# A change to a kernel

A Trainium2 kernel in raw Bass. Each change is traced through the code before it is run; then its result is given, and at the end why.

## The inputs

The reference program's inputs, by name, type and shape:

~~~text
x: float32 [2, 512, 1024]
ctx_4096: float32 [2, 1024, 1024]
L0_attn_attn_qkvw: float32 [1024, 3072]
L0_attn_attn_qkvb: float32 [3072]
L0_attn_attn_ow: float32 [1024, 1024]
L0_attn_attn_ob: float32 [1024]
L0_xattn_x1_scale: float32 [1]
L0_xattn_x1_zp: float32 [1]
L0_xattn_x2_scale: float32 [1]
L0_xattn_x2_zp: float32 [1]
L0_ffn_W_base: float32 [1024, 1024]
L0_ffn_b_base: float32 [1024]
L0_ffn_W_router: float32 [8, 1024]
L0_ffn_A: float32 [8, 16, 1024]
L0_ffn_B: float32 [8, 1024, 16]
~~~

## The kernel

This version passes the check below. Parts that the changes do not touch are left out, as marked.

~~~python
import concourse.bass as bass
from concourse import mybir
from concourse.alu_op_type import AluOpType as ALU
from contextlib import ExitStack
def decoder_layer(nc, xT, x, wqkv, qkvb, ow, ob, ctx_in, scales, wbT, bb, art, bt, out):
    f32, f32r, bf16, u32 = mybir.dt.float32, mybir.dt.float32r, mybir.dt.bfloat16, mybir.dt.uint32
    ACT = mybir.ActivationFunctionType
    AX = mybir.AxisListType.X
    P = 128
    H = x.shape[1]
    TOK = x.shape[0]
    NB = ctx_in.shape[0]
    S = TOK // NB
    KT = H // P
    HD = 32
    HPG = P // HD
    G = H // P
    QT = S // P
    NS = HPG * QT
    UNITS = G * NB
    SM_SCALE = float(HD) ** -0.5
    NE = 8
    ER = art.shape[2] - NE
    R = ER // NE
    SCALING = 32.0 / R
    EPS = 1e-5
    QMAX = 255.0
    MAGIC = 1.5 * 2.0 ** 23
    PACK_HI2, PACK_LO, SHIFT = HD, 2 * HD, 3 * HD
    NT = TOK // P
    PACK_INC = 6 * 16
    es = ExitStack()
    with es:
        KB = 1024
        base = 16512
        def at(name, off, shape, dt):
            return nc.alloc_sbuf_tensor_at(name, shape, dt, offset=base + int(off * KB))
# ... lines 38 to 40 left out
        w_hi = at("w_hi", 64, [P, 3, KT, P], f32r)
        w_lo = at("w_lo", 76, [P, 3, KT, P], f32r)
        w_raw = at("w_raw", 88, [P, 3, KT, P], f32)
        q_hi = at("q_hi", 100, [P, S], f32r)
        q_lo = at("q_lo", 102, [P, S], f32r)
        k_hi = at("k_hi", 104, [P, S], f32r)
        k_lo = at("k_lo", 106, [P, S], f32r)
        qp = at("qp", 108, [P, 2, HPG, S], f32r)
        kp = at("kp", 124, [P, 2, HPG, S], f32r)
# ... lines 50 to 62 stand in the diff
        c_q = at("c_q", 204, [P, H], bf16)
        m_col = at("m_col", 206, [P, NS], f32)
        sc = at("sc", 206.0625, [P, 12], f32)
        consts = at("consts", 206.125, [P, 4], f32)
# ... lines 67 to 71 left out
        rt = at("rt", 206.59375, [P, 40], f32)
# ... lines 73 to 94 left out
        bt_raw = at("bt_raw", 100, [P, H], f32)
        xb = at("xb", 180, [P, 2, H], f32)
# ... lines 97 to 121 stand in the diff
        wq_in = [es.enter_context(nc.semaphore(f"wq_in{half}")) for half in range(2)]
        w_first = [es.enter_context(nc.semaphore(f"w_first{n}")) for n in (1, 2)]
        by_parity = {n: [es.enter_context(nc.semaphore(f"{n}_{q}")) for q in range(2)]
                     for n in ("a_in", "xr_in", "x2_in", "x2_out", "o_out")}
        packed = [es.enter_context(nc.semaphore(f"packed{j}")) for j in range(HPG)]
# ... lines 127 to 137 left out
        def stages(s):
            if not isinstance(s, int):
                return True, True, True
# ... lines 141 to 146 stand in the diff
        def bank(i, lo=0, hi=512):
            return banks[i][:, lo:hi]
        @block.sync
        def _(sp):
# ... lines 151 to 153 left out
            for half in range(2):
                ks = slice(half * KT // 2, (half + 1) * KT // 2)
                sp.dma_start(w_raw[:, 0, ks], wqkv[0, :, 0, ks]).then_inc(wq_in[half], 16)
                if half == 0:
# ... lines 158 to 164 stand in the diff
                sp.dma_start(sc[:, n:n + 1], scales[n].rearrange("(a n) -> a n", a=1).to_broadcast([P, 1])).then_inc(sem["const_in"], 16)
            for k in range(KT):
                load_x(1, k)
            sp.dma_start(ob_sb[:, :], ob.rearrange("(a n) -> a n", a=1).to_broadcast([P, H])).then_inc(sem["const_w"], 16)
# ... lines 169 to 175 left out
                    sp.wait_ge(sem["st_mm"], NS * (s - 2) + QT * (j + 1))
                for dst, row, src in parts:
                    sp.dma_start(dst[row:row + HD, par, j, :].bitcast(f32), src[rows, :].bitcast(f32)).then_inc(packed[j], 16)
            def load_ow(h, projected):
                sp.wait_ge(sem["proj_done"], projected)
                for k in range(KT):
                    sp.dma_start(big_raw[:, k, h * S:(h + 1) * S], ow[k * P:(k + 1) * P, h * S:(h + 1) * S]).then_inc(big_in[h][k], 16)
            def load_c2(b):
                sp.wait_ge(sem["c2_out"], 16 * KT * (b + 1))
                sp.dma_start(c2[:, b], c2_d[b * KT:(b + 1) * KT].rearrange("k p n -> p k n")).then_inc(c2_in[b], 16)
# ... lines 186 to 191 stand in the diff
                    if not isinstance(s, int) or s >= 1:
                        wait_alone(sp, sem["ctxq_ok"], s)
                    sp.dma_start(c_raw[:, :], ctx_tiles[bass.ds(s, 1)].rearrange("a p n -> (a p) n")).then_inc(sem["ctxq_in"], 16)
                if proj and par == 0 and (not isinstance(s, int) or s < UNITS - 2):
                    if isinstance(s, int) and s == 0:
                        sp.wait_ge(sem["wq_lo"], 2)
                    wait_alone(sp, sem["w_split"], 3 * (g + 1) - 1)
                    sp.dma_start(w_raw[:].rearrange("p a k c -> p (a k c)"), wq_v[bass.ds(g + 1, 1)].rearrange("a p n -> (a p) n")).then_inc(sem["w_in"], 16)
                if isinstance(s, int) and s == UNITS - 1:
# ... lines 201 to 211 stand in the diff
                    if 2 not in early:
                        pack(s, par, 2, "q")
                if maxima:
                    sp.wait_ge(sem["m_ok"], s)
                    for half in range(2):
                        sp.dma_start(qp[SHIFT + half:SHIFT + half + 1, 1 - par, :, :].rearrange("a j (t q) -> a (j t) q", q=P).bitcast(f32),
                                     m_row[:, half, :].bitcast(f32)).then_inc(sem["shift_in"], 16)
                if isinstance(s, int) and s == UNITS - 1:
                    sp.wait_ge(sem["proj_done"], 3 * UNITS)
# ... lines 221 to 253 left out
                sp.wait_ge(sem["ctx_ok"], UNITS - 1 + q)
                sp.dma_start(cx_raw[:, q, KT - 1, :], ctxs[:, 0:P]).then_inc(sem["cx7_in"], 16)
            for j in range(HPG):
                sp.wait_ge(packed[j], PACK_INC * UNITS)
            sp.wait_ge(sem["ctx_out"], 16 * (UNITS - 3))
            load_first_tile(0)
            load_c2(1)
# ... lines 261 to 270 stand in the diff
            load_residual(1, 1, 0)
# ... lines 272 to 294 left out
                    sp.wait_ge(sem["xb_ok"], n - 1)
# ... lines 296 to 310 left out
                wait_alone(sp, sem["o_ok"], n + 1)
# ... lines 312 to 334 left out
        def _(pe):
            def split_mm(dst, lhs, rhs, k, last_k, first=None):
                for n, (a, b) in enumerate(((0, 0), (0, 1), (1, 0))):
# ... lines 338 to 353 stand in the diff
                cols = slice(par * S, (par + 1) * S)
# ... lines 355 to 360 stand in the diff
                        mm = nc.tensor.transpose(bank(PROJ0, t * P, (t + 1) * P), vT[:, t * P:(t + 1) * P], ident[:, :])
                    mm.then_inc(sem["vt_mm"], 1)
                def project(n):
                    piece, k = n // KT, n % KT
                    dst = bank(PROJ1 if piece != 1 else PROJ0)
                    if first and piece == 0 and k in (0, KT // 2):
                        pe.wait_ge(sem["wq_lo"], 1 + 2 * k // KT)
                    elif k == 0:
                        pe.wait_ge(sem["w_split"], 3 * g + piece)
                        if piece == 0 and not first:
                            pe.wait_ge(sem["vT_ok"], s)
                        if piece == 1 and not first:
                            pe.wait_ge(sem["v_ok"], s)
                        if piece == 2:
                            pe.wait_ge(sem["lo_ok"], 2 * s + 1)
                    if isinstance(s, int) and s < NB and piece == 0:
                        pe.wait_ge(sem["x_lo_ok"], s * KT + k + 1)
                    mm = split_mm(dst, (w_hi[:, piece, k, :], w_lo[:, piece, k, :]),
                                  (big_hi[:, k, cols], big_lo[:, k, cols]), k, KT - 1)
                    if k == KT - 1:
                        mm.then_inc(sem["proj_done"], 1)
                def score(n):
# ... lines 383 to 409 stand in the diff
                        pe.wait_ge(sem["ctx_ok"], s - 2)
                    for t in range(QT):
                        pe.wait_ge(sem["exp_ok"], NS * (s - 1) - QT + t + 1)
                        for j in range(HPG):
                            mm = nc.tensor.matmul(banks[context_bank(s - 2)][j * HD:(j + 1) * HD, :], v_nat[:, par, t, j * HD:(j + 1) * HD],
                                                  probs[:, j, t, :], start=(t == 0), stop=(t == QT - 1), skip_group_check=True)
                    mm.then_inc(sem["pv_mm"], 1)
                def last_steps():
                    sums = 0
# ... lines 419 to 430 stand in the diff
                                    pe.wait_ge(c2_in[sums // (2 * KT)], 16)
                                if sums == 2 * KT:
                                    pe.wait_ge(sem["ctx_ok"], UNITS - 1)
                                column_sums(sums // (2 * KT), sums % (2 * KT))
                                sums += 1
                    if maxima:
# ... lines 437 to 440 left out
                if not proj:
                    last_steps()
                    return
                done = 0
# ... lines 445 to 459 stand in the diff
                h, k = n // KT, n % KT
                mm = nc.tensor.matmul(bank(2 - 2 * b + h), onesb[:, :], c2[:, b, k, h * 512:(h + 1) * 512],
# ... lines 462 to 468 stand in the diff
                    pe.wait_ge(sem["cx_lo_ok"], n + 1)
# ... lines 470 to 473 left out
                elif not isinstance(n, int) or n >= 1:
                    pe.wait_ge(sem["r1_ok"], n)
                for k in range(KT):
                    if isinstance(n, int) and n < 2 and h == 0 and k == KT - 1:
# ... lines 478 to 485 stand in the diff
                                  (big_hi[:, k, h * 512:(h + 1) * 512], big_lo[:, k, h * 512:(h + 1) * 512]), k, KT - 1)
                mm.then_inc(sem["a_mm" if h else "a_half"], 1)
            def transpose_c1(m):
# ... lines 489 to 492 left out
                for k in range(KT):
                    mm = nc.tensor.transpose(c1p[:, k * P:(k + 1) * P], c1[:, k * P:(k + 1) * P], identb[:, :])
# ... lines 495 to 531 left out
                    pe.wait_ge(sem["hw_ok"], n)
# ... lines 533 to 539 left out
                        pe.wait_ge(sem["r3_ok"], n - 1)
# ... lines 541 to 552 left out
                pe.wait_ge(sem["hw_ok"], n + 1)
                if not isinstance(n, int) or n >= 1:
                    pe.wait_ge(sem["hwtlo_ok"], n)
# ... lines 556 to 559 left out
                nc.tensor.transpose(banks[5][:, 0:P], hw[:, :], ident[:, :]).then_inc(sem["hwt_mm"], 1)
            def experts(n, par, halves=(0, 1)):
                pe.wait_ge(sem["hwtlo_ok"], n + 1)
# ... lines 563 to 567 left out
                mm.then_inc(sem["c_mm" if h else "c_half"], 1)
# ... lines 569 to 589 left out
        def _(act):
            def split_x(b, ks):
                cols = slice(b * S, (b + 1) * S)
                for k in ks:
# ... lines 594 to 600 stand in the diff
                nc.scalar.activation(big_hi[:, k, cols], big_raw[:, k, cols], ACT.Identity).then_inc(sem["ow_hi"], 1)
# ... lines 602 to 631 stand in the diff
                    if prev:
                        wait_alone(act, sem["vt_mm"], s)
                    nc.scalar.activation(vT[:, :], bank(PROJ1), ACT.Identity,
                                         bias=bias[:, bass.ds(g, 1), 2:3].rearrange("p a b -> p (a b)")).then_inc(sem["vT_ok"], 1)
# ... lines 636 to 646 left out
                act.wait_ge(sem["st_mm"], NS * (UNITS - 1 + q))
# ... lines 648 to 739 left out
                act.wait_ge(sem["nm3"], n + 1)
                if not more:
                    nc.scalar.activation(r3[:, par, 0:512], r3[:, par, 0:512], ACT.Identity, scale=mv[:, 0, 2:3], bias=mv[:, 0, 3:4]).then_inc(sem["o_first"], 1)
                    return
                nc.scalar.activation(r3[:, par, :], r3[:, par, :], ACT.Identity, scale=mv[:, 0, 2:3], bias=mv[:, 0, 3:4]).then_inc(sem["o_ok"], 1)
# ... lines 745 to 752 left out
        def _(pool):
            def split_w(g_next, piece, done):
                if done is None:
                    pool.wait_ge(w_first[piece - 1], 16)
                else:
# ... lines 758 to 792 stand in the diff
                if proj:
                    wait_alone(pool, sem["ctxq_in"], 16 * (s + 1))
# ... lines 795 to 809 stand in the diff
            def residual(par, i):
                pool.wait_ge(by_parity["xr_in"][par], 16 * (i + 1))
                nc.gpsimd.tensor_tensor(xres[:, par, :], xres[:, par, :], ob_sb[:, :], ALU.add).then_inc(sem["xr_ok"], 1)
# ... lines 813 to 857 left out
                    pool.wait_ge(sem["r3_ok"], n - 1)
                nc.gpsimd.tensor_tensor(xb[:, par, :], x2s[:, par, :], bb_sb[:, :], ALU.add).then_inc(sem["xb_ok"], 1)
# ... lines 860 to 868 left out
        @block.vector
# ... lines 870 to 877 stand in the diff
                    if b == 0 and k in (0, 2):
                        split_wq(k // 2)
# ... lines 880 to 914 stand in the diff
                def low(piece):
                    dve.wait_ge(sem["hi_ok"], 2 * s + piece + 1)
                    hi, lo = ((q_hi, q_lo), (k_hi, k_lo))[piece]
                    nc.vector.scalar_tensor_tensor(lo[:, :], bank(PROJ1 if piece == 0 else PROJ0),
                                                   bias[:, bass.ds(g, 1), piece:piece + 1].rearrange("p a b -> p (a b)"),
                                                   hi[:, :].bitcast(f32), ALU.add, ALU.subtract).then_inc(sem["lo_ok"], 1)
# ... lines 921 to 925 left out
                def round_context():
                    dve.wait_ge(sem["ctxq_2"], s + 1)
                    nc.vector.tensor_scalar(c_q[:, :], c_raw[:, :], MAGIC, consts[:, 2:3], ALU.add, ALU.subtract).then_inc(sem["ctxq_ok"], 1)
                if maxima:
                    dve.wait_ge(sem["vt_mm"], s)
# ... lines 931 to 956 stand in the diff
                        dve.wait_ge(sem["shift_in"], 32 * (s - 1))
# ... lines 958 to 965 stand in the diff
            step(3, 1, 1)
# ... lines 967 to 972 left out
            def column_correction(b):
                dve.wait_ge(sem["cs_mm"], b + 1)
                for h in range(2):
                    last = nc.vector.tensor_scalar(corr[:, b, h * 512:(h + 1) * 512], bank(2 - 2 * b + h), sc[:, 9:10], sc[:, 5:6], ALU.mult, ALU.mult)
# ... lines 977 to 980 left out
            def split_last_group(q):
                dve.wait_ge(sem["cx7_hi"], q + 1)
                nc.vector.tensor_tensor(cx_lo[q][:, KT - 1, :], cx_raw[:, q, KT - 1, :], cx_hi[q][:, KT - 1, :].bitcast(f32), ALU.subtract).then_inc(sem["cx7_lo"], 1)
# ... lines 984 to 990 stand in the diff
            split_last_group(0)
# ... lines 992 to 1031 left out
                    dve.wait_ge(sem["c_mm"], n - 1)
# ... lines 1033 to 1035 left out
            def route(n):
# ... lines 1037 to 1040 left out
                nc.vector.max_index(ridx[:, :], rt[:, 0:8], logits).then_inc(sem["rv2"], 1)
                nc.vector.tensor_scalar(rt[:, 16:17], rt[:, 0:1], -1.0, None, ALU.mult).then_inc(sem["rv3"], 1)
# ... lines 1043 to 1060 stand in the diff
                    dve.wait_ge(sem["hwt_mm"], n)
                nc.vector.tensor_tensor(hw[:, :].rearrange("p (e r) -> p e r", r=R), banks[4][:, 0:ER].rearrange("p (e r) -> p e r", r=R),
                                        rt[:, 24:32].unsqueeze(2).to_broadcast([P, NE, R]), ALU.mult).then_inc(sem["hw_ok"], 1)
            def split_hw(n):
                dve.wait_ge(sem["hwt_mm"], n + 1)
                if not isinstance(n, int) or n >= 1:
                    dve.wait_ge(sem["c_mm"], n)
                nc.vector.tensor_copy(hwT_hi[:, :], banks[5][:, 0:P]).then_inc(sem["hwthi_ok"], 1)
                dve.wait_ge(sem["hwthi_ok"], n + 1)
                nc.vector.tensor_tensor(hwT_lo[:, :], banks[5][:, 0:P], hwT_hi[:, :].bitcast(f32), ALU.subtract).then_inc(sem["hwtlo_ok"], 1)
# ... lines 1071 to 1113 left out
            nc.vector.tensor_scalar(sc[:, 11:12], sc[:, 9:10], sc[:, 10:11], float(H), ALU.mult, ALU.mult).then_inc(sem["sc_ok"], 1)
            dve.wait_ge(sem["sc_ok"], 5)
# ... lines 1116 to 1137 left out
                    dve.wait_ge(sem["c_mm"], n + 1)
                dve.wait_ge(sem["xb_ok"], n + 1)
# ... lines 1140 to 1145 left out
                    last.then_inc(sem["r3_ok"], 1)
                    dve.wait_ge(sem["r3_ok"], n + 1)
                if not isinstance(n, int) or n >= 1:
                    dve.wait_ge(sem["o_ok"], n)
# ... lines 1150 to 1155 left out
                    dve.wait_ge(sem["c_mm" if h else "c_half"], n + 1 if h else 1)
                    nc.vector.tensor_tensor(r3[:, par, cols], bank(2 * par + h), xb[:, par, cols], ALU.add).then_inc(sem["r3_ok" if h else "r3_half"], 1)
                    dve.wait_ge(sem["r3_ok" if h else "r3_half"], n + 1 if h else 1)
                    last = nc.vector.bn_stats(st[:, 0, h, :], r3[:, par, cols])
                last.then_inc(sem["st3"], 1)
                aggregate(0, n + 1, "st3", "mv3", "ve3")
                minus_mean(0, n + 1, "rstd3", "nm3")
                dve.wait_ge(sem["nm3"], n + 1)
                nc.vector.tensor_scalar(r3[:, par, 512:1024], r3[:, par, 512:1024], mv[:, 0, 2:3], mv[:, 0, 3:4], ALU.mult, ALU.add).then_inc(sem["o_second"], 1)
# ... lines 1165 to 1175 left out
def kernel(x, ctx_4096, L0_attn_attn_qkvw, L0_attn_attn_qkvb, L0_attn_attn_ow, L0_attn_attn_ob,
# ... lines 1177 to 1181 left out
    P = 128
    B, S, H = x.shape
# ... lines 1184 to 1198 left out
    E, R, _ = L0_ffn_A.shape
# ... lines 1200 to 1208 left out
~~~

## The check

Each version is built for the chip and then run in the instruction-level simulator with its race detector on. The run must end, and the outputs must be finite and agree with the reference within bounds. A version can fail by a data race, a semaphore race, a deadlock, NaN or inf, wrong values, a read of memory that it has not written, or a refusal by the build. The simulator fills memory that was never written with NaN and refuses most reads of bytes that still belong to an earlier tile.

## Change 1, to the kernel above

~~~diff
--- before.py
+++ after.py
@@ -50,13 +50,14 @@
         probs = at("probs", 140, [P, HPG, QT, S], f32)
         v_nat = at("v_nat", 172, [P, 2, QT, P], f32)
         vT = at("vT", 176, [P, S], f32)
-        psumk = at("psumk", 178, [P, HPG, S], f32)
-        recip = at("recip", 186, [P, S], f32)
+        l_col = at("l_col", 178, [P, 2, NS], f32)
+        r_col = at("r_col", 178.125, [P, NS], f32)
+        r_row = at("r_row", 178.25, [NS, P], f32)
+        r_all = at("r_all", 186, [P, S], f32)
         ctxs = at("ctxs", 188, [P, S], f32)
         ident = at("ident", 190, [P, P], f32)
         identb = at("identb", 190.5, [P, P], bf16)
         m_row = at("m_row", 190.75, [NS, 2, P], f32r)
-        ones = at("ones", 191.75, [P, HD], f32)
         bias = at("bias", 191.875, [P, G, 3], f32)
         c_raw = at("c_raw", 192, [P, H], f32)
         ob_sb = at("ob_sb", 200, [P, H], f32)
@@ -97,25 +98,32 @@
         x2s = at("x2s", 192, [P, 2, H], f32)
         bb_sb = at("bb_sb", 200, [P, H], f32)
         banks = [es.enter_context(nc.psum_tensor(f"bank{i}", [P, 512], f32)) for i in range(8)]
-        PROJ0, PROJ1, MAX0, ST0, CTX, LSUM = 0, 1, 2, 4, 6, 7
+        PROJ0, PROJ1, ST0, CTX = 0, 1, 4, 6
+        MAX = (2, 3, 7)
         def rows_bank(s):
-            return PROJ1 if isinstance(s, int) and s == UNITS else LSUM
+            return PROJ1 if isinstance(s, int) and s == UNITS else PROJ0
+        def recip_bank(s):
+            if isinstance(s, int) and s >= UNITS:
+                return PROJ1 if s == UNITS else MAX[2]
+            return CTX
         def context_bank(u):
             return PROJ0 if isinstance(u, int) and u == UNITS - 2 else CTX
         ctx_d = nc.dram_tensor("ctx_scratch", [H, TOK], f32).ap()
         c2_d = nc.dram_tensor("c2_scratch", [NB * KT, P, H], bf16).ap()
         x2_d = nc.dram_tensor("x2_scratch", [TOK, H], f32).ap()
+        r_d = nc.dram_tensor("r_scratch", [NS, P], f32).ap()
+        r_heads = r_d.rearrange("(j t) q -> j (t q)", t=QT)
         ctx_v = ctx_d.rearrange("(k p) t -> p k t", p=P)
         ctx_tiles = ctx_in.rearrange("b (k p) n -> (b k) p n", p=P)
-        names = """x_hi_ok x_lo_ok wq_hi wq_lo const_in w_in w_hi_ok w_split proj_done hi_ok lo_ok vT_ok vt_mm v_ok
-        max_mm rowmax m_mm m_hi_ok m_ok shift_in st_mm exp_ok pool_sum psum_ok pv_mm l_mm recip_ok ctx_ok
+        names = """x_hi_ok x_lo_ok wq_hi wq_lo bias_in const_in w_in w_hi_ok w_split proj_done hi_ok lo_ok vT_ok vt_mm v_ok
+        max_mm rowmax m_mm m_hi_ok m_ok shift_in st_mm exp_ok sum_ok pv_mm r_ok r_mm r_row_ok r_out r_in ctx_ok
         ctx_out const_ok idb_ok ctxq_in ctxq_1 ctxq_2 ctxq_ok c2_out ow_hi ow_lo wb_in const_w
         cs_mm corr_ok sc_ok
         cx_hi_ok cx_lo_ok cx7_in cx7_hi cx7_lo xr_ok a_half a_mm r1_half r1_ok st1 mv1 ve1 rstd1 nm1 x1_ok qp1 qp2 c1_ok tr_mm c1T_ok
         rs_mm b_mm k1 kc_ok x1c_ok t_ok r2_ok st2 mv2 ve2 rstd2 nm2 x2_ok
         bt_in bt_hi_ok bt_ok art_in wb_hi wb_lo_even wb_lo_odd xt_mm xt_ok xthi_ok xtlo_ok h_mm rv1 rv2 rv3 re_ok
-        rw1 rw2 rw3 rw4 rw5 comb_ok hw_ok hwt_mm hwthi_ok hwtlo_ok c_mm c_half xb_ok r3_ok st3 mv3 ve3 rstd3 nm3
-        o_ok o_first o_second r3_half passed minus_ok""".split()
+        rw1 weights comb_ok hw_ok hwt_mm hwthi_ok hwtlo_ok c_mm c_half xb_ok r3_ok st3 mv3 ve3 rstd3 nm3
+        o_ok o_first o_second r3_half passed plus_ok scale_q w_scaled""".split()
         sem = {n: es.enter_context(nc.semaphore(n)) for n in names}
         big_in = [[es.enter_context(nc.semaphore(f"big_in{b}_{k}")) for k in range(KT)] for b in range(NB)]
         c2_in = [es.enter_context(nc.semaphore(f"c2_in{b}")) for b in range(NB)]
@@ -141,6 +149,8 @@
             return s < UNITS, 1 <= s <= UNITS, s >= 2
         def divides(s):
             return not isinstance(s, int) or s >= 3
+        def score_slot(n):
+            return 2 + (38 * n + 14) // 15
         def wait_alone(eng, semaphore, value):
             eng.wait_ge(semaphore, value)
             eng.sem_inc(sem["passed"], 1)
@@ -158,7 +168,7 @@
                     load_x(0, 0)
             for k in range(1, KT):
                 load_x(0, k)
-            sp.dma_start(bias[:, :, :], qkvb).then_inc(sem["const_in"], 16)
+            sp.dma_start(bias[:, :, :], qkvb).then_inc(sem["bias_in"], 16)
             for n in (1, 2):
                 sp.dma_start(w_raw[:, n], wqkv[0, :, n]).then_inc(w_first[n - 1], 16)
             for n in range(4):
@@ -186,6 +196,17 @@
             def store_context(u, q, gu):
                 wait_alone(sp, sem["ctx_ok"], u + 1)
                 sp.dma_start(ctx_d[bass.ds(gu * P, P), q * S:(q + 1) * S], ctxs[:, :]).then_inc(sem["ctx_out"], 16)
+            def store_recip(u):
+                wait_alone(sp, sem["r_row_ok"], u + 1)
+                if not isinstance(u, int) or u >= 1:
+                    wait_alone(sp, sem["r_in"], 16 * HPG * u)
+                sp.dma_start(r_d, r_row[:, :]).then_inc(sem["r_out"], 16)
+            def spread_recip(u):
+                wait_alone(sp, sem["r_out"], 16 * (u + 1))
+                if not isinstance(u, int) or u >= 1:
+                    wait_alone(sp, sem["ctx_ok"], u)
+                for j in range(HPG):
+                    sp.dma_start(r_all[j * HD:(j + 1) * HD, :], r_heads[j:j + 1, :].to_broadcast([HD, S])).then_inc(sem["r_in"], 16)
             def step(s, par, g):
                 proj, maxima, finish = stages(s)
                 if proj:
@@ -201,11 +222,16 @@
                     load_ow(0, 3 * s)
                 if divides(s) and (not isinstance(s, int) or s < UNITS):
                     store_context(s - 3, 1 - par, g - 2 + par)
+                if finish:
+                    store_recip(s - 2)
                 if proj:
                     sp.wait_ge(sem["lo_ok"], 2 * s + 1)
                     early = range(HPG if isinstance(s, int) and s < 2 else 2)
                     for j in early:
                         pack(s, par, j, "q")
+                if finish:
+                    spread_recip(s - 2)
+                if proj:
                     sp.wait_ge(sem["lo_ok"], 2 * s + 2)
                     pack(s, par, 0, "k")
                     pack(s, par, 1, "k")
@@ -261,10 +287,11 @@
             store_context(UNITS - 3, 1, G - 2)
             load_last_group(0)
             store_context(UNITS - 2, 0, G - 1)
+            store_recip(UNITS - 1)
+            spread_recip(UNITS - 1)
             load_ow(1, 3 * UNITS)
             sp.wait_ge(sem["ctx_out"], 16 * (UNITS - 2))
             load_first_tile(1)
-            sp.wait_ge(sem["l_mm"], UNITS)
             load_residual(0, 0, 0)
             load_last_group(1)
             store_context(UNITS - 1, 1, G - 1)
@@ -338,16 +365,6 @@
                     mm = nc.tensor.matmul(dst, lhs[a], rhs[b], start=(k == 0 and n == 0) if first is None else False,
                                           stop=(k == last_k and n == 2))
                 return mm
-            def row_sums(u):
-                pe.wait_ge(sem["psum_ok"], HPG * (u + 1))
-                if not isinstance(u, int) or u + 2 <= UNITS:
-                    pe.wait_ge(sem["m_ok"], u + 2)
-                if isinstance(u, int) and u >= UNITS - 2:
-                    pe.wait_ge(sem["recip_ok"], u)
-                for j in range(HPG):
-                    mm = nc.tensor.matmul(banks[LSUM][j * HD:(j + 1) * HD, :], ones[:, :], psumk[:, j, :],
-                                          start=True, stop=True, skip_group_check=True)
-                mm.then_inc(sem["l_mm"], 1)
             def step(s, par, g):
                 proj, maxima, finish = stages(s)
                 first = isinstance(s, int) and s == 0
@@ -355,6 +372,8 @@
                 def transpose_v():
                     pe.wait_ge(sem["vT_ok"], s)
                     pe.wait_ge(sem["lo_ok"], 2 * s)
+                    if not isinstance(s, int) or s >= 2:
+                        pe.wait_ge(sem["m_ok"], s - 1)
                     if isinstance(s, int) and s == 1:
                         pe.wait_ge(sem["const_ok"], 1)
                     for t in range(QT):
@@ -383,27 +402,35 @@
                     j, t = n // QT, n % QT
                     if t == 0:
                         pe.wait_ge(packed[j], PACK_INC * s)
-                    if n >= 2:
-                        pe.wait_ge(sem["rowmax"], NS * (s - 1) + n - 1)
-                    nc.tensor.matmul(bank(MAX0 + n % 2), qp[0:SHIFT, 1 - par, j, t * P:(t + 1) * P],
+                    if n >= 3:
+                        pe.wait_ge(sem["sum_ok"], NS * (s - 1) + n - 2)
+                    elif n == 0 and (not isinstance(s, int) or s >= 2):
+                        pe.wait_ge(sem["sum_ok"], NS * (s - 1))
+                    nc.tensor.matmul(bank(MAX[n % 3]), qp[0:SHIFT, 1 - par, j, t * P:(t + 1) * P],
                                      kp[0:SHIFT, 1 - par, j, :], start=True, stop=True).then_inc(sem["max_mm"], 1)
                 def maxima_to_rows():
                     pe.wait_ge(sem["rowmax"], NS * s)
-                    if not isinstance(s, int) or 3 <= s < UNITS:
-                        pe.wait_ge(sem["recip_ok"], s - 2)
+                    if proj:
+                        pe.wait_ge(sem["lo_ok"], 2 * s + 2)
                     nc.tensor.transpose(banks[rows_bank(s)][0:NS, 0:P], m_col[:, :], ident[:, :]).then_inc(sem["m_mm"], 1)
+                def recip_to_rows():
+                    pe.wait_ge(sem["r_ok"], s - 1)
+                    if divides(s):
+                        pe.wait_ge(sem["ctx_ok"], s - 2)
+                    nc.tensor.transpose(banks[recip_bank(s)][0:NS, P:2 * P], r_col[:, :], ident[:, :]).then_inc(sem["r_mm"], 1)
                 def score_t(n):
                     j, t = n // QT, n % QT
                     if n == 0:
                         pe.wait_ge(sem["shift_in"], 32 * (s - 1))
                         if isinstance(s, int) and s == 2:
-                            pe.wait_ge(sem["minus_ok"], 1)
+                            pe.wait_ge(sem["plus_ok"], 1)
                     if n >= 2:
                         pe.wait_ge(sem["exp_ok"], NS * (s - 2) + n - 1)
                     nc.tensor.matmul(bank(ST0 + n % 2), kp[0:SHIFT + 2, par, j, t * P:(t + 1) * P],
                                      qp[0:SHIFT + 2, par, j, :], start=True, stop=True).then_inc(sem["st_mm"], 1)
                 def context():
                     pe.wait_ge(sem["v_ok"], s - 1)
+                    pe.wait_ge(sem["r_row_ok"], s - 1)
                     if isinstance(s, int) and s == UNITS:
                         pe.wait_ge(sem["v_ok"], s)
                     elif divides(s):
@@ -419,12 +446,10 @@
                     for n in range(NS):
                         if maxima:
                             score(n)
-                            if n == 1:
-                                row_sums(s - 3)
+                        if n == 2:
+                            recip_to_rows()
                         score_t(n)
                         if not maxima:
-                            if n == 4:
-                                row_sums(s - 3)
                             until = (n + 1) * 8 // 5 if n < 10 else 2 * KT + (n - 9) * 2 * KT // 6
                             while sums < until:
                                 if sums % (2 * KT) == 0:
@@ -445,15 +470,15 @@
                 for q in range(3 * NS):
                     if proj and q % 2 == 0:
                         project(q // 2)
-                    if maxima and done < NS and 15 * (q - FIRST_SCORE) >= 32 * done:
+                    if maxima and done < NS and q == score_slot(done):
                         score(done)
                         done += 1
                     if maxima and q == 3 * NS - 3:
                         maxima_to_rows()
                     if finish and q % 3 == 2:
                         score_t(q // 3)
-                    if divides(s) and q == 4:
-                        row_sums(s - 3)
+                    if finish and q == 6:
+                        recip_to_rows()
                 if finish:
                     context()
             def column_sums(b, n):
@@ -462,7 +487,6 @@
                                       start=(k == 0), stop=(k == KT - 1))
                 if n == 2 * KT - 1:
                     mm.then_inc(sem["cs_mm"], 1)
-            FIRST_SCORE = 11
             steps_of(pe, step)
             def out_project(n, par, h):
                 if h == 0:
@@ -478,8 +502,6 @@
                         pe.wait_ge(sem["cx7_lo"], n + 1)
                     if isinstance(n, int) and n == 0:
                         pe.wait_ge(sem["ow_lo"], h * KT + k + 1)
-                    if isinstance(n, int) and n == 0 and h == 0 and k == 5:
-                        row_sums(UNITS - 1)
                     if h and k == KT // 2 and (not isinstance(n, int) or n >= 1):
                         transpose_c1(n - 1)
                     mm = split_mm(bank(h), (cx_hi[par][:, k, :], cx_lo[par][:, k, :]),
@@ -594,7 +616,7 @@
                     act.wait_ge(big_in[b][k], 16)
                     nc.scalar.activation(big_hi[:, k, cols], big_raw[:, k, cols], ACT.Identity).then_inc(sem["x_hi_ok"], 1)
             split_x(0, range(KT))
-            act.wait_ge(sem["const_in"], 16 * 5)
+            act.wait_ge(sem["scale_q"], 1)
             def round_ow(h, k):
                 cols = slice(h * S, (h + 1) * S)
                 act.wait_ge(big_in[h][k], 32)
@@ -602,30 +624,39 @@
             def step(s, par, g):
                 proj, maxima, finish = stages(s)
                 prev = not isinstance(s, int) or s >= 1
-                for i in range(NS):
+                def exp_scores(i):
                     j, t = i // QT, i % QT
-                    if finish:
-                        act.wait_ge(sem["st_mm"], NS * (s - 2) + i + 1)
-                        if t == 0 and (not isinstance(s, int) or s >= 3):
-                            if j == 0:
-                                act.wait_ge(sem["pv_mm"], s - 2)
-                            act.wait_ge(sem["psum_ok"], HPG * (s - 3) + j + 1)
-                        nc.scalar.activation(probs[:, j, t, :], bank(ST0 + i % 2), ACT.Exp, scale=SM_SCALE).then_inc(sem["exp_ok"], 1)
-                    if proj and i in (4, 10):
-                        piece = 0 if i == 4 else 1
-                        wait_alone(act, sem["proj_done"], 3 * s + piece + 1)
-                        if prev:
-                            for h in range(HPG):
-                                wait_alone(act, packed[h], PACK_INC * s)
-                        nc.scalar.activation((q_hi, k_hi)[piece][:, :], bank(PROJ1 if piece == 0 else PROJ0), ACT.Identity,
-                                             bias=bias[:, bass.ds(g, 1), piece:piece + 1].rearrange("p a b -> p (a b)")).then_inc(sem["hi_ok"], 1)
-                    if isinstance(s, int) and s == 0 and i in (4, 10):
-                        split_x(1, range(5) if i == 4 else range(5, KT))
-                    if isinstance(s, int) and s == UNITS - 1 and i >= NS - KT:
-                        round_ow(0, i - (NS - KT))
-                    if isinstance(s, int) and s == UNITS + 1 and i == 6:
+                    act.wait_ge(sem["st_mm"], NS * (s - 2) + i + 1)
+                    if i == 0 and (not isinstance(s, int) or s >= 3):
+                        act.wait_ge(sem["pv_mm"], s - 2)
+                    nc.scalar.activation(probs[:, j, t, :], bank(ST0 + i % 2), ACT.Exp).then_inc(sem["exp_ok"], 1)
+                def exp_sum(n):
+                    act.wait_ge(sem["rowmax"], NS * (s - 1) + n + 1)
+                    nc.scalar.activation(bank(MAX[n % 3]), bank(MAX[n % 3]), ACT.Exp, bias=m_col[:, n:n + 1],
+                                         accum_out=l_col[:, 1 - par, n:n + 1]).then_inc(sem["sum_ok"], 1)
+                def round_piece(piece):
+                    wait_alone(act, sem["proj_done"], 3 * s + piece + 1)
+                    if prev:
+                        for h in range(HPG):
+                            wait_alone(act, packed[h], PACK_INC * s)
+                    nc.scalar.activation((q_hi, k_hi)[piece][:, :], bank(PROJ1 if piece == 0 else PROJ0), ACT.Identity,
+                                         bias=bias[:, bass.ds(g, 1), piece:piece + 1].rearrange("p a b -> p (a b)")).then_inc(sem["hi_ok"], 1)
+                done = 0
+                for q in range(3, 3 * NS + 3):
+                    if finish and q % 3 == 0:
+                        exp_scores(q // 3 - 1)
+                    if maxima and done < NS and q == (score_slot(done) + 3 if proj else 3 * done + 3):
+                        exp_sum(done)
+                        done += 1
+                    if proj and q in (16, 33):
+                        round_piece(0 if q == 16 else 1)
+                    if isinstance(s, int) and s == 0 and q in (16, 33):
+                        split_x(1, range(5) if q == 16 else range(5, KT))
+                    if isinstance(s, int) and s == UNITS - 1 and q % 3 == 0 and q // 3 > NS - KT:
+                        round_ow(0, q // 3 - 1 - (NS - KT))
+                    if isinstance(s, int) and s == UNITS + 1 and q == 21:
                         split_first_tile(0)
-                    if isinstance(s, int) and s == UNITS + 1 and i == 12:
+                    if isinstance(s, int) and s == UNITS + 1 and q == 39:
                         split_last_group(0)
                 if proj:
                     act.wait_ge(sem["proj_done"], 3 * s + 3)
@@ -758,35 +789,23 @@
                     pool.wait_ge(sem["w_in"], 16 * g_next)
                 if done is not None:
                     wait_alone(pool, sem["proj_done"], done)
+                if piece == 0:
+                    nc.gpsimd.tensor_scalar(w_raw[:, 0], w_raw[:, 0], SM_SCALE, 0.0, ALU.mult, ALU.add).then_inc(sem["w_scaled"], 1)
+                    wait_alone(pool, sem["w_scaled"], g_next)
                 nc.gpsimd.tensor_scalar(w_hi[:, piece], w_raw[:, piece], 1.0, 0.0, ALU.mult, ALU.add).then_inc(sem["w_hi_ok"], 1)
                 pool.wait_ge(sem["w_hi_ok"], 3 * g_next + piece)
                 nc.gpsimd.tensor_tensor(w_lo[:, piece], w_raw[:, piece], w_hi[:, piece].bitcast(f32), ALU.subtract).then_inc(sem["w_split"], 1)
-            for half in range(2):
-                ks = slice(half * KT // 2, (half + 1) * KT // 2)
-                pool.wait_ge(wq_in[half], 16)
-                nc.gpsimd.tensor_scalar(w_hi[:, 0, ks], w_raw[:, 0, ks], 1.0, 0.0, ALU.mult, ALU.add).then_inc(sem["wq_hi"], 1)
             nc.gpsimd.memset(ident[:, :], 0.0).then_inc(sem["idb_ok"], 1)
-            nc.gpsimd.memset(ones[:, :], 1.0).then_inc(sem["idb_ok"], 1)
             nc.gpsimd.memset(onesb[:, :], 1.0).then_inc(sem["idb_ok"], 1)
             nc.gpsimd.memset(consts[:, 0:1], -0.5).then_inc(sem["idb_ok"], 1)
             nc.gpsimd.iota(iota[:, :], [[1, NE]], channel_multiplier=0, allow_small_or_imprecise_dtypes=True).then_inc(sem["idb_ok"], 1)
-            pool.wait_ge(sem["idb_ok"], 5)
+            pool.wait_ge(sem["idb_ok"], 4)
             nc.gpsimd.affine_select(out=ident[:, :], in_=ident[:, :], compare_op=ALU.not_equal, fill=1.0,
                                     base=0, pattern=[[-1, P]], channel_multiplier=1).then_inc(sem["idb_ok"], 1)
-            pool.wait_ge(sem["idb_ok"], 6)
+            pool.wait_ge(sem["idb_ok"], 5)
             nc.gpsimd.tensor_copy(identb[:, :], ident[:, :]).then_inc(sem["const_ok"], 1)
             split_w(0, 1, None)
             split_w(0, 2, None)
-            def add_keys(s, j):
-                u = s - 2
-                pool.wait_ge(sem["exp_ok"], NS * u + QT * (j + 1))
-                if j == 0 and (not isinstance(s, int) or s >= 3):
-                    pool.wait_ge(sem["l_mm"], s - 2)
-                nc.gpsimd.tensor_tensor(psumk[:, j, :], probs[:, j, 0, :], probs[:, j, 1, :], ALU.add).then_inc(sem["pool_sum"], 1)
-                pool.wait_ge(sem["pool_sum"], 2 * HPG * u + 2 * j + 1)
-                nc.gpsimd.tensor_tensor(psumk[:, j, :], psumk[:, j, :], probs[:, j, 2, :], ALU.add).then_inc(sem["pool_sum"], 1)
-                pool.wait_ge(sem["pool_sum"], 2 * HPG * u + 2 * j + 2)
-                nc.gpsimd.tensor_tensor(psumk[:, j, :], psumk[:, j, :], probs[:, j, 3, :], ALU.add).then_inc(sem["psum_ok"], 1)
             def step(s, par, g):
                 proj, maxima, finish = stages(s)
                 split = proj and par == 1 and (not isinstance(s, int) or s < UNITS - 1)
@@ -795,15 +814,8 @@
                     if isinstance(s, int) and s == 0:
                         pool.wait_ge(sem["sc_ok"], 3)
                     nc.gpsimd.tensor_scalar(c_raw[:, :], c_raw[:, :], sc[:, 6:7], sc[:, 3:4], ALU.mult, ALU.add).then_inc(sem["ctxq_1"], 1)
-                if finish:
-                    add_keys(s, 0)
                 if split:
                     split_w(g + 1, 0, 3 * s + 1)
-                if finish:
-                    add_keys(s, 1)
-                    add_keys(s, 2)
-                    add_keys(s, 3)
-                if split:
                     split_w(g + 1, 1, 3 * s + 2)
                     split_w(g + 1, 2, 3 * s + 3)
             steps_of(pool, step)
@@ -870,8 +882,11 @@
         def _(dve):
             def split_wq(half):
                 ks = slice(half * KT // 2, (half + 1) * KT // 2)
+                dve.wait_ge(wq_in[half], 16)
+                nc.vector.tensor_scalar(w_hi[:, 0, ks], w_raw[:, 0, ks], SM_SCALE, None, ALU.mult).then_inc(sem["wq_hi"], 1)
                 dve.wait_ge(sem["wq_hi"], half + 1)
-                nc.vector.tensor_tensor(w_lo[:, 0, ks], w_raw[:, 0, ks], w_hi[:, 0, ks].bitcast(f32), ALU.subtract).then_inc(sem["wq_lo"], 1)
+                nc.vector.scalar_tensor_tensor(w_lo[:, 0, ks], w_raw[:, 0, ks], SM_SCALE, w_hi[:, 0, ks].bitcast(f32),
+                                               ALU.mult, ALU.subtract).then_inc(sem["wq_lo"], 1)
             def split_x(b, ks):
                 cols = slice(b * S, (b + 1) * S)
                 for k in ks:
@@ -880,35 +895,45 @@
                     dve.wait_ge(sem["x_hi_ok"], b * KT + k + 1)
                     nc.vector.tensor_tensor(big_lo[:, k, cols], big_raw[:, k, cols], big_hi[:, k, cols].bitcast(f32), ALU.subtract).then_inc(sem["x_lo_ok"], 1)
             split_x(0, range(KT))
-            dve.wait_ge(sem["const_in"], 16 * 5)
-            nc.vector.reciprocal(sc[:, 4:5], sc[:, 0:1])
-            nc.vector.reciprocal(sc[:, 6:7], sc[:, 2:3])
-            nc.vector.tensor_scalar(sc[:, 5:6], sc[:, 0:1], sc[:, 2:3], None, ALU.mult)
-            nc.vector.tensor_scalar(sc[:, 7:8], sc[:, 1:2], 0.0, QMAX, ALU.max, ALU.min)
-            nc.vector.tensor_scalar(sc[:, 8:9], sc[:, 3:4], 0.0, QMAX, ALU.max, ALU.min).then_inc(sem["sc_ok"], 1)
-            dve.wait_ge(sem["sc_ok"], 1)
-            nc.vector.tensor_scalar(sc[:, 7:9], sc[:, 7:9], MAGIC, -MAGIC, ALU.add, ALU.add).then_inc(sem["sc_ok"], 1)
-            dve.wait_ge(sem["sc_ok"], 2)
-            nc.vector.tensor_tensor(sc[:, 9:10], sc[:, 7:8], sc[:, 1:2], ALU.subtract)
-            nc.vector.tensor_tensor(sc[:, 10:11], sc[:, 8:9], sc[:, 3:4], ALU.subtract).then_inc(sem["sc_ok"], 1)
-            dve.wait_ge(sem["sc_ok"], 3)
-            for n in range(2):
-                last = nc.vector.tensor_scalar(consts[:, 1 + n:2 + n], sc[:, 7 + n:8 + n], MAGIC, None, ALU.add)
-            last.then_inc(sem["sc_ok"], 1)
-            dve.wait_ge(sem["sc_ok"], 4)
+            dve.wait_ge(sem["bias_in"], 16)
+            nc.vector.tensor_scalar(bias[:, :, 0], bias[:, :, 0], SM_SCALE, None, ALU.mult).then_inc(sem["scale_q"], 1)
+            def quant_constants():
+                dve.wait_ge(sem["const_in"], 16 * 4)
+                nc.vector.reciprocal(sc[:, 4:5], sc[:, 0:1])
+                nc.vector.reciprocal(sc[:, 6:7], sc[:, 2:3])
+                nc.vector.tensor_scalar(sc[:, 5:6], sc[:, 0:1], sc[:, 2:3], None, ALU.mult)
+                nc.vector.tensor_scalar(sc[:, 7:8], sc[:, 1:2], 0.0, QMAX, ALU.max, ALU.min)
+                nc.vector.tensor_scalar(sc[:, 8:9], sc[:, 3:4], 0.0, QMAX, ALU.max, ALU.min).then_inc(sem["sc_ok"], 1)
+                dve.wait_ge(sem["sc_ok"], 1)
+                nc.vector.tensor_scalar(sc[:, 7:9], sc[:, 7:9], MAGIC, -MAGIC, ALU.add, ALU.add).then_inc(sem["sc_ok"], 1)
+                dve.wait_ge(sem["sc_ok"], 2)
+                nc.vector.tensor_tensor(sc[:, 9:10], sc[:, 7:8], sc[:, 1:2], ALU.subtract)
+                nc.vector.tensor_tensor(sc[:, 10:11], sc[:, 8:9], sc[:, 3:4], ALU.subtract).then_inc(sem["sc_ok"], 1)
+                dve.wait_ge(sem["sc_ok"], 3)
+                for n in range(2):
+                    last = nc.vector.tensor_scalar(consts[:, 1 + n:2 + n], sc[:, 7 + n:8 + n], MAGIC, None, ALU.add)
+                last.then_inc(sem["sc_ok"], 1)
+                dve.wait_ge(sem["sc_ok"], 4)
             def split_ow(h, k):
                 cols = slice(h * S, (h + 1) * S)
                 dve.wait_ge(sem["ow_hi"], h * KT + k + 1)
                 nc.vector.tensor_tensor(big_lo[:, k, cols], big_raw[:, k, cols], big_hi[:, k, cols].bitcast(f32), ALU.subtract).then_inc(sem["ow_lo"], 1)
             def divide(u):
-                if not isinstance(u, int) or u >= 1:
-                    dve.wait_ge(sem["ctx_ok"], u)
-                dve.wait_ge(sem["l_mm"], u + 1)
-                nc.vector.reciprocal(recip[:, :], bank(LSUM)).then_inc(sem["recip_ok"], 1)
-                dve.wait_ge(sem["recip_ok"], u + 1)
+                dve.wait_ge(sem["r_in"], 16 * HPG * (u + 1))
+                dve.wait_ge(sem["pv_mm"], u + 1)
                 if not isinstance(u, int) or u >= 1:
                     dve.wait_ge(sem["ctx_out"], 16 * u)
-                nc.vector.tensor_tensor(ctxs[:, :], bank(context_bank(u)), recip[:, :], ALU.mult).then_inc(sem["ctx_ok"], 1)
+                nc.vector.tensor_tensor(ctxs[:, :], bank(context_bank(u)), r_all[:, :], ALU.mult).then_inc(sem["ctx_ok"], 1)
+            def invert_sums(u, q):
+                dve.wait_ge(sem["sum_ok"], NS * (u + 1))
+                if not isinstance(u, int) or u >= 1:
+                    dve.wait_ge(sem["r_mm"], u)
+                nc.vector.reciprocal(r_col[:, :], l_col[:, q]).then_inc(sem["r_ok"], 1)
+            def copy_recip(u):
+                dve.wait_ge(sem["r_mm"], u + 1)
+                if not isinstance(u, int) or u >= 1:
+                    dve.wait_ge(sem["r_out"], 16 * u)
+                nc.vector.tensor_copy(r_row[:, :], banks[recip_bank(u + 2)][0:NS, P:2 * P]).then_inc(sem["r_row_ok"], 1)
             def step(s, par, g):
                 proj, maxima, finish = stages(s)
                 begin = isinstance(s, int) and s == 0
@@ -931,26 +956,31 @@
                     if not isinstance(s, int) or s >= 3:
                         dve.wait_ge(sem["pv_mm"], s - 2)
                     nc.vector.tensor_copy(v_nat[:, 1 - par].rearrange("p t c -> p (t c)"), bank(PROJ0)).then_inc(sem["v_ok"], 1)
-                if divides(s) and proj:
+                if divides(s):
                     divide(s - 3)
+                if finish:
+                    invert_sums(s - 2, par)
                 for n in range(NS):
                     if maxima:
                         dve.wait_ge(sem["max_mm"], NS * (s - 1) + n + 1)
                         if n == 0 and (not isinstance(s, int) or s >= 2):
                             dve.wait_ge(sem["m_mm"], s - 1)
-                        nc.vector.reduce_max(m_col[:, n:n + 1], bank(MAX0 + n % 2), AX).then_inc(sem["rowmax"], 1)
-                    if proj and n in (3, 10):
-                        low(0 if n == 3 else 1)
+                        nc.vector.reduce_max(m_col[:, n:n + 1], bank(MAX[n % 3]), AX, negate=True).then_inc(sem["rowmax"], 1)
+                    if finish and n == 2:
+                        copy_recip(s - 2)
+                    if proj and n in (5, 11):
+                        low(0 if n == 5 else 1)
                     if proj and n == 8 and not begin:
                         clip_context()
-                    if begin and n in (3, 10):
-                        split_x(1, range(4) if n == 3 else range(4, KT))
-                    if proj and n == 12 and not begin:
+                    if begin and n in (5, 11):
+                        split_x(1, range(4) if n == 5 else range(4, KT))
+                    if proj and n == 13 and not begin:
                         round_context()
                 if begin:
+                    quant_constants()
                     clip_context()
                     round_context()
-                    nc.vector.memset(kp[SHIFT:SHIFT + 2, :, :, :].bitcast(f32), -1.0).then_inc(sem["minus_ok"], 1)
+                    nc.vector.memset(kp[SHIFT:SHIFT + 2, :, :, :].bitcast(f32), 1.0).then_inc(sem["plus_ok"], 1)
                 if maxima:
                     dve.wait_ge(sem["m_mm"], s)
                     if not isinstance(s, int) or s >= 2:
@@ -958,8 +988,6 @@
                     nc.vector.tensor_copy(m_row[:, 0, :], banks[rows_bank(s)][0:NS, 0:P]).then_inc(sem["m_hi_ok"], 1)
                     dve.wait_ge(sem["m_hi_ok"], s)
                     nc.vector.tensor_tensor(m_row[:, 1, :], banks[rows_bank(s)][0:NS, 0:P], m_row[:, 0, :].bitcast(f32), ALU.subtract).then_inc(sem["m_ok"], 1)
-                if not proj:
-                    divide(s - 3)
             step(0, 0, 0)
             step(1, 1, 0)
             step(2, 0, 1)
@@ -984,7 +1012,9 @@
             for k in range(2):
                 split_ow(0, k)
             divide(UNITS - 2)
+            invert_sums(UNITS - 1, 1)
             column_correction(0)
+            copy_recip(UNITS - 1)
             for k in range(2, KT):
                 split_ow(0, k)
             split_first_tile(0)
@@ -1043,18 +1073,18 @@
                 dve.wait_ge(sem["rv2"], n + 1)
                 nc.vector.tensor_copy(rt[:, 21:23], ridx[:, 0:2]).then_inc(sem["rw1"], 1)
                 dve.wait_ge(sem["re_ok"], n + 1)
-                nc.vector.tensor_tensor(rt[:, 17:18], rt[:, 8:9], rt[:, 9:10], ALU.add).then_inc(sem["rw2"], 1)
-                dve.wait_ge(sem["rw2"], n + 1)
-                nc.vector.reciprocal(rt[:, 18:19], rt[:, 17:18]).then_inc(sem["rw3"], 1)
-                dve.wait_ge(sem["rw3"], n + 1)
-                nc.vector.tensor_scalar(rt[:, 19:21], rt[:, 8:10], rt[:, 18:19], SCALING, ALU.mult, ALU.mult).then_inc(sem["rw4"], 1)
-                dve.wait_ge(sem["rw4"], n + 1)
+                nc.vector.tensor_tensor(rt[:, 17:18], rt[:, 8:9], rt[:, 9:10], ALU.add).then_inc(sem["weights"], 1)
+                dve.wait_ge(sem["weights"], 4 * n + 1)
+                nc.vector.reciprocal(rt[:, 18:19], rt[:, 17:18]).then_inc(sem["weights"], 1)
+                dve.wait_ge(sem["weights"], 4 * n + 2)
+                nc.vector.tensor_scalar(rt[:, 19:21], rt[:, 8:10], rt[:, 18:19], SCALING, ALU.mult, ALU.mult).then_inc(sem["weights"], 1)
+                dve.wait_ge(sem["weights"], 4 * n + 3)
                 dve.wait_ge(sem["rw1"], n + 1)
                 for e in range(2):
                     last = nc.vector.tensor_scalar(rt[:, 24 + 8 * e:32 + 8 * e], iota[:, :], rt[:, 21 + e:22 + e], rt[:, 19 + e:20 + e],
                                                    ALU.is_equal, ALU.mult)
-                last.then_inc(sem["rw5"], 1)
-                dve.wait_ge(sem["rw5"], n + 1)
+                last.then_inc(sem["weights"], 1)
+                dve.wait_ge(sem["weights"], 4 * n + 4)
                 nc.vector.tensor_tensor(rt[:, 24:32], rt[:, 24:32], rt[:, 32:40], ALU.add).then_inc(sem["comb_ok"], 1)
                 dve.wait_ge(sem["comb_ok"], n + 1)
                 if not isinstance(n, int) or n >= 1:
~~~

### Trace

1. Hunks in order.
 - SBUF: `psumk`, `recip`, `ones` go; `l_col`, `r_col`, `r_row`, `r_all` come.
 - Banks: `MAX = (2, 3, 7)`, `rows_bank` gives PROJ0 or PROJ1, new `recip_bank`; new DRAM `r_d` and semaphore names.
 - New `score_slot`; the bias load moves to `bias_in`.
 - SP: `store_recip`, `spread_recip` and their calls; the `l_mm` wait goes.
 - PE: `row_sums` goes; `transpose_v`, `score`, `maxima_to_rows` and `context` get new waits; `recip_to_rows` comes.
 - ACT: the loop becomes q = 3..50 with `exp_scores`, `exp_sum`, `round_piece`.
 - Pool: scales piece 0 of w_raw; drops `add_keys`.
 - DVE: `split_wq` scales, bias is scaled, `quant_constants` moves, `divide` uses `r_all`, `invert_sums` and `copy_recip` come, the maxima are negated, kp rows become +1.
 - Router: four semaphores fold into `weights`.

2. Sizes. S=512, H=1024 and NB=2 give KT=8, QT=4, NS=16, UNITS=16. `l_col` takes 128 B at 178, `r_col` 64 B at 178.125, `r_row` 512 B at 178.25, and `r_all` 2 KiB at 186..188, below `ctxs` at 188. All lie inside the old psumk and recip bytes. `xb` (180..188) overlays `r_all` only in the tail, as it did `recip`.

3. Start-up. Five `const_in` DMAs become four, and `quant_constants` waits 64. The bias scale waits `bias_in` 16, and ACT waits `scale_q` 1 before its first use. `split_wq` waits `wq_in[half]`, writes w_hi, waits `wq_hi`, writes w_lo. `idb_ok` now has memsets of ident, onesb, consts plus iota, four in all, then affine_select makes 5. These counts agree.

4. Pool scaling. `w_scaled` for g_next=1 is 1 and the wait is 1; for g_next=7 it is 7. The in-place write precedes both splits by that wait.

5. Can score(n) overwrite a bank that ACT still uses? In step 1, score(3) waits sum_ok 1, which is exp_sum(0) on bank 2. In step s, score(15) waits 16(s-1)+13, which covers exp_sum(12) on the same bank. score(0) at s>=2 waits 16(s-1), all of the previous step. Within the scores every reuse is ordered.

6. m_col reuse. exp_sum reads m_col[:, n] as bias. The next reduce_max(0) waits max_mm, whose score(0) waited for the previous step's full sum_ok, so the overwrite is ordered. The VectorE read and the ScalarE in-place access of one bank are ordered by `rowmax`. fp32 PSUM writes by ScalarE are legal.

7. Slots. score_slot(0)=2, (1)=5, (2)=8, (3)=10, (15)=40. All are distinct and below 48. exp_sum(15) comes at q=43 on a projecting step. With proj false it comes at 3*15+3=48, after exp_scores(15) at the same q.

8. l_col parity. Step 1 (par 1) writes index 0; step 2 invert_sums(0, 0) reads index 0. Step 16 (par 0) writes index 1; the tail's invert_sums(15, 1) reads it. invert_sums(u) waits sum_ok 16(u+1). r_col reuse waits r_mm u.

9. Reciprocal path for u=0: r_ok 1, transpose, r_mm 1, copy, r_row_ok 1, store, r_out 16, four DMAs raise r_in to 64, and divide waits 64. For a middle u=5, store_recip waits r_in 320 so r_d is free, spread_recip waits ctx_ok 5 so r_all is free, and divide waits 384. Every DMA wait is for the full count, so completions cannot be mistaken. The tail calls u=15 once on each side.

10. Deadlock question: SP waits r_row_ok s-1 before the step's q packs. That needs reduce_max 0..2 of step s, PE at q=6 with score(2) at q=8, and exp sums of step s-1. Those scores use packs from step s-1, already issued. No cycle appears.

11. Bank 6 and bank 0. recip_to_rows waits ctx_ok s-2, so divide(s-3) has read bank 6; context waits r_row_ok s-1, so copy_recip has read it. maxima_to_rows waits lo_ok 2s+2, after the last read of k in PROJ0; transpose_v waits m_ok s-1. At s=16 copy_recip (n=2) precedes rowmax 256, which maxima_to_rows waits for on bank 1. At s=17 bank 7 is entered after r_ok 16, hence after sum_ok 256. These close.

12. Who else uses banks 2 and 3? `column_sums(b, n)` writes `bank(2 - 2 * b + h)`. In step 17 (`not maxima`) the PE loop at n=0 issues score_t(0), then `until = (n + 1) * 8 // 5` = 1, so column_sums(0, 0) runs with h=0: a matmul into bank 2.

13. Last user of bank 2 before it: exp_sum(15) of step 16, since 15 % 3 = 0 and MAX[0]=2. ScalarE reads and rewrites the whole bank there. Does the PE wait for it? The waits before column_sums(0, 0) are taken in turn.
 - Step 16 score(15) waits sum_ok 240+13=253; exp_sum(15) makes 256.
 - maxima_to_rows waits rowmax 256, which is the condition that merely allows exp_sum(15) to start.
 - context of step 16 waits exp_ok up to 240, given by exp_scores(15), issued on ACT before exp_sum(15) (step 7).
 - score_t(0) of step 17 waits shift_in 512: rowmax, PE transpose, DVE copies to m_ok 16, SP DMA. No ACT completion of exp_sum(15) is in it.
 - `c2_in[0]` is a load after c2_out. Its call site is left out, but sum_ok is a new name that unchanged lines cannot wait on directly, so the load likely brings no order with `exp_sum(15)`.

14. Could a later wait cover it? score_t(2) waits exp_ok 241, which follows exp_sum(15) on ACT, and recip_to_rows waits r_ok 16, which rests on sum_ok 256. Both come at n=2. column_sums(0, 0) comes at n=0, and two more into bank 2 at n=1 (16//5=3). Hence nothing orders them after exp_sum(15). Before the change only reduce_max used the bank, and rowmax 256 covered that. The Trainium skill's PSUM page states that a TensorE write and a ScalarE access of one bank and quadrant at once is a collision, which the hardware does not arbitrate.

15. Remaining hunks. The router's `weights` takes four increments per n, with waits 4n+1 to 4n+4, in order. Signs agree: m_col holds -max, bias adds it, and kp shift rows of +1 add it in score_t. SM_SCALE is applied once, to weights and bias of q. The lost `l_mm` wait before load_residual guarded psumk bytes; the preceding spread_recip wait on r_out 256 covers r_row, r_col and l_col.

16. Weighing: values and handshakes agree, and no cycle was found. The one fault is exp_sum(15) of step 16 on bank 2 against column_sums(0, 0) of step 17. The long DMA chain likely separates them in time, but no semaphore does, and a race detector looks for the ordering. The forecast is a data race on a PSUM bank.

Verdict before the run: it fails with a data race (chance of passing: 22 in 100).

### Result

The version failed with a data race.

~~~text
PsumBankConflict: PSUM bank conflict (core 0): PE WRITE(bank2) and the earlier Activation WRITE(bank2) both use PSUM bank 2, partitions 0-31, and nothing orders them: the earlier instruction is Activation instruction #568 and engine PE is only synchronized with Activation instructions through #567.
Prior Instruction I-4371 : ACT Activation wait:S[rowmax]>=256 out=[dt.float32@bank2_set:[[512, 128], [1, 512]], dt.float32@l_col_64_set+31:[[32, 128], [1, 1]]] in=[dt.float32@bank2_set:[[512, 128], [1, 512]], dt.float32@m_col_76_set+15:[[16, 128], [1, 1]], 1, 0] func=ActivationFunctionType.Exp  update:S[sum_ok]++1
Current Instruction I-2498 :  PE Matmult wait:S[c2_in0]>=16 out=[dt.float32@bank2_set:[[512, 128], [1, 512]]] in=[dt.bfloat16@c2_86_set:[[16384, 128], [1, 512]], dt.bfloat16@onesb_79_set:[[128, 128], [1, 128]]] start_tensor_calc=True stop_tensor_calc=False tile_size=(128, 128) tile_position=(0, 0) 
~~~

## Trying a fix

Steps 12 to 14 found it: Activation #568 is exp_sum(15), started by rowmax 256, against column_sums(0, 0) on bank 2. PE needs sum_ok 256 first. Dropping the l_mm wait also leaves load_residual(0, 0, 0) unordered after context; pv_mm 16 restores that.

~~~diff
--- before.py
+++ after.py
@@ -293,4 +293,5 @@
             sp.wait_ge(sem["ctx_out"], 16 * (UNITS - 2))
             load_first_tile(1)
+            sp.wait_ge(sem["pv_mm"], UNITS)
             load_residual(0, 0, 0)
             load_last_group(1)
@@ -455,4 +456,6 @@
                                 if sums % (2 * KT) == 0:
                                     pe.wait_ge(c2_in[sums // (2 * KT)], 16)
+                                if sums == 0:
+                                    pe.wait_ge(sem["sum_ok"], NS * UNITS)
                                 if sums == 2 * KT:
                                     pe.wait_ge(sem["ctx_ok"], UNITS - 1)
~~~

sum_ok 256 covers exp_sum(15) on bank 2 and exp_sum(13) on bank 3, and ACT reaches it without anything from step 17. pv_mm 16 needs loads that SP has already issued, so no cycle should arise. Both waits are for final counts. The remaining risk is a second conflict in the tail, where the layout and several bank users are left out, or wrong values that the race stopped the run from showing. Chance of passing: 77 in 100.

The patched version passed the check.

The run confirms that `sum_ok` 256 before `column_sums(0, 0)` ends the conflict; the patched version was not run on a chip. That wait cures the fault and could also stand just before the loop of the last step. The `pv_mm` wait was not tested alone and guesses at left-out lines: "unordered after context" is unproven, since the body of `load_residual` is not printed. It holds that load until the last context matmuls are done, whether or not the load needs it.

## Why change 1 failed

The rule stands in the message and in the Trainium skill's PSUM page: a TensorE write and a ScalarE access to one bank and quadrant must be ordered, as the chip does not arbitrate. Before the change only `reduce_max` used the bank after the scores, and the `rowmax` wait in `maxima_to_rows` protected it. A chip would be harmed whenever the two overlap; whether the long shift chain usually separates them is not run.

The trace in hindsight. The forecast was right, by the real cause. Steps 12 to 14 decided it and hold, and the message names the same pair.

Step 15 rests on left-out lines where it says what the removed `l_mm` wait guarded, since the body of `load_residual` is not printed; the run does not settle it, because the patched version has a `pv_mm` wait there. Step 9's single tail call for u=15 infers how far the DVE and SP steps run. Step 13 could not see the call site of `load_c2(0)`; the message settles that its wait brings no order with `exp_sum(15)`. Step 10's finding of no cycle agrees with the patched version, whose added waits cannot remove one.

To carry over. When a change adds a new last user of a PSUM bank on another engine, trace the next phase's first access to that bank by a different engine and check that some wait covers the new user's completion, not merely the event that lets it start.
